# Routing dropped tokens to spare record rows and removing bounds checks from the indirect DMAs

A Trainium2 kernel in raw Bass, reviewed for correctness before it was run.

## The reference

~~~python
import numpy as np
import jax
import jax.numpy as jnp
def _softmax(x, axis=-1):
    return jax.nn.softmax(x, axis=axis)
def _gelu(x):
    return jax.nn.gelu(x, approximate=True)
def _silu(x):
    return jax.nn.silu(x)
def _sigmoid(x):
    return jax.nn.sigmoid(x)
def _layernorm(x, axis=-1, eps=1e-05):
    m = jnp.mean(x, axis=axis, keepdims=True)
    v = jnp.var(x, axis=axis, keepdims=True)
    return (x - m) / jnp.sqrt(v + eps)
def _scatter_add(tgt, idx, src, axis=0):
    return tgt.at[idx].add(src)
def _segment_sum(src, seg, n):
    return jax.ops.segment_sum(src, seg, n)
kernel_name = 'mk_seq_postln_d1_jaxref_r8_aacaab'
def setup_inputs(seed: int=0):
    np.random.seed(seed)
    _w = jnp.asarray
    def _L0_attn_setup():
        import jax, jax.numpy as jnp
        import numpy as np
        NUM_HEADS = 16
        key = jax.random.key(seed)
        x = jax.random.normal(key, (4, 256, 128), dtype=jnp.float32)
        return {'x': x}
    _L0_attn_in = _L0_attn_setup()
    def _L0_ffn_setup():
        import jax, jax.numpy as jnp
        import numpy as np
        E, K, NG, TG = (64, 8, 8, 4)
        CAP = 128
        SCALE = 2.5
        def _route(x_flat, gate_weight, e_bias):
            T = x_flat.shape[0]
            logits = x_flat.astype(jnp.float32) @ gate_weight.astype(jnp.float32).T
            scores = jax.nn.sigmoid(logits)
            sfc = scores + e_bias[None, :]
            group_scores = jax.lax.top_k(sfc.reshape(T, NG, E // NG), 2)[0].sum(-1)
            _, gidx = jax.lax.top_k(group_scores, TG)
            gmask = jnp.zeros((T, NG), jnp.float32).at[jnp.arange(T)[:, None], gidx].set(1.0)
            smask = jnp.repeat(gmask, E // NG, axis=1)
            tmp = jnp.where(smask > 0, sfc, 0.0)
            _, topk_idx = jax.lax.top_k(tmp, K)
            topk_w = jnp.take_along_axis(scores, topk_idx, axis=1)
            topk_w = topk_w / (topk_w.sum(-1, keepdims=True) + 1e-20)
            return (topk_idx, topk_w * SCALE)
        def _moe_forward(hidden_states, gate_weight, e_bias, w1, w2, w3, shared_gate, shared_up, shared_down):
            B, S, H = hidden_states.shape
            T = B * S
            x = hidden_states.reshape(T, H)
            topk_idx, topk_w = _route(x, gate_weight, e_bias)
            Sk = T * K
            flat_e = topk_idx.reshape(-1)
            order = jnp.argsort(flat_e)
            sorted_e = flat_e[order]
            counts = jax.ops.segment_sum(jnp.ones((Sk,), jnp.int32), flat_e, num_segments=E)
            offsets = jnp.cumsum(counts) - counts
            pos = jnp.arange(Sk) - offsets[sorted_e]
            tok_sorted = x[order // K]
            xe = jnp.zeros((E, CAP, H), x.dtype).at[sorted_e, pos].set(tok_sorted, mode='drop')
            h = jax.nn.silu(jnp.einsum('ech,efh->ecf', xe, w1)) * jnp.einsum('ech,efh->ecf', xe, w3)
            ye = jnp.einsum('ecf,ehf->ech', h, w2)
            pos_c = jnp.minimum(pos, CAP - 1)
            vals = ye[sorted_e, pos_c]
            vals = jnp.where((pos < CAP)[:, None], vals, 0.0)
            flat_w = topk_w.reshape(-1)[order].astype(vals.dtype)
            flat_t = (jnp.arange(Sk) // K)[order]
            out = jax.ops.segment_sum(vals * flat_w[:, None], flat_t, num_segments=T)
            shared = jax.nn.silu(x @ shared_gate.T) * (x @ shared_up.T) @ shared_down.T
            return (out + shared).reshape(B, S, H)
        key = jax.random.key(seed)
        ks = jax.random.split(key, 9)
        B, S, H, F = (1, 256, 128, 64)
        bound = 1.0 / 32.0
        return {'hidden_states': jax.random.normal(ks[0], (B, S, H), jnp.float32), 'gate_weight': jax.random.uniform(ks[1], (E, H), jnp.float32, -bound, bound), 'e_bias': jnp.zeros((E,), jnp.float32), 'w1': jax.random.normal(ks[2], (E, F, H), jnp.float32) * 0.02, 'w2': jax.random.normal(ks[3], (E, H, F), jnp.float32) * 0.02, 'w3': jax.random.normal(ks[4], (E, F, H), jnp.float32) * 0.02, 'shared_gate': jax.random.normal(ks[5], (2 * F, H), jnp.float32) * 0.02, 'shared_up': jax.random.normal(ks[6], (2 * F, H), jnp.float32) * 0.02, 'shared_down': jax.random.normal(ks[7], (H, 2 * F), jnp.float32) * 0.02}
    _L0_ffn_in = _L0_ffn_setup()
    _d = {'L0_attn_x': _L0_attn_in['x'], 'L0_ffn_gate_weight': _L0_ffn_in['gate_weight'], 'L0_ffn_e_bias': _L0_ffn_in['e_bias'], 'L0_ffn_w1': _L0_ffn_in['w1'], 'L0_ffn_w2': _L0_ffn_in['w2'], 'L0_ffn_w3': _L0_ffn_in['w3'], 'L0_ffn_shared_gate': _L0_ffn_in['shared_gate'], 'L0_ffn_shared_up': _L0_ffn_in['shared_up'], 'L0_ffn_shared_down': _L0_ffn_in['shared_down']}
    _x0 = _d['L0_attn_x']
    _d['L0_attn_x'] = jax.random.normal(jax.random.fold_in(jax.random.key(seed), 1), (8, 512, 128), dtype=_x0.dtype)
    del _x0
    return _d
def reference(L0_attn_x, L0_ffn_gate_weight, L0_ffn_e_bias, L0_ffn_w1, L0_ffn_w2, L0_ffn_w3, L0_ffn_shared_gate, L0_ffn_shared_up, L0_ffn_shared_down):
    def _L0_attn_ref(x):
        import jax, jax.numpy as jnp
        import numpy as np
        NUM_HEADS = 16
        B, T, D = x.shape
        H = NUM_HEADS
        hd = D // H
        xh = x.reshape(B, T, H, hd)
        x_centered = xh - jnp.mean(xh, axis=1, keepdims=True)
        corr = jnp.einsum('bthd,bThd->bhtT', x_centered, x_centered)
        corr = jax.nn.softmax(corr, axis=-1)
        out = jnp.einsum('bhtT,bThd->bthd', corr, xh)
        return out.reshape(B, T, D)
    def _L0_ffn_ref(hidden_states, gate_weight, e_bias, w1, w2, w3, shared_gate, shared_up, shared_down):
        import jax, jax.numpy as jnp
        import numpy as np
        E, K, NG, TG = (64, 8, 8, 4)
        CAP = 128
        SCALE = 2.5
        def _route(x_flat, gate_weight, e_bias):
            T = x_flat.shape[0]
            logits = x_flat.astype(jnp.float32) @ gate_weight.astype(jnp.float32).T
            scores = jax.nn.sigmoid(logits)
            sfc = scores + e_bias[None, :]
            group_scores = jax.lax.top_k(sfc.reshape(T, NG, E // NG), 2)[0].sum(-1)
            _, gidx = jax.lax.top_k(group_scores, TG)
            gmask = jnp.zeros((T, NG), jnp.float32).at[jnp.arange(T)[:, None], gidx].set(1.0)
            smask = jnp.repeat(gmask, E // NG, axis=1)
            tmp = jnp.where(smask > 0, sfc, 0.0)
            _, topk_idx = jax.lax.top_k(tmp, K)
            topk_w = jnp.take_along_axis(scores, topk_idx, axis=1)
            topk_w = topk_w / (topk_w.sum(-1, keepdims=True) + 1e-20)
            return (topk_idx, topk_w * SCALE)
        def _moe_forward(hidden_states, gate_weight, e_bias, w1, w2, w3, shared_gate, shared_up, shared_down):
            B, S, H = hidden_states.shape
            T = B * S
            x = hidden_states.reshape(T, H)
            topk_idx, topk_w = _route(x, gate_weight, e_bias)
            Sk = T * K
            flat_e = topk_idx.reshape(-1)
            order = jnp.argsort(flat_e)
            sorted_e = flat_e[order]
            counts = jax.ops.segment_sum(jnp.ones((Sk,), jnp.int32), flat_e, num_segments=E)
            offsets = jnp.cumsum(counts) - counts
            pos = jnp.arange(Sk) - offsets[sorted_e]
            tok_sorted = x[order // K]
            xe = jnp.zeros((E, CAP, H), x.dtype).at[sorted_e, pos].set(tok_sorted, mode='drop')
            h = jax.nn.silu(jnp.einsum('ech,efh->ecf', xe, w1)) * jnp.einsum('ech,efh->ecf', xe, w3)
            ye = jnp.einsum('ecf,ehf->ech', h, w2)
            pos_c = jnp.minimum(pos, CAP - 1)
            vals = ye[sorted_e, pos_c]
            vals = jnp.where((pos < CAP)[:, None], vals, 0.0)
            flat_w = topk_w.reshape(-1)[order].astype(vals.dtype)
            flat_t = (jnp.arange(Sk) // K)[order]
            out = jax.ops.segment_sum(vals * flat_w[:, None], flat_t, num_segments=T)
            shared = jax.nn.silu(x @ shared_gate.T) * (x @ shared_up.T) @ shared_down.T
            return (out + shared).reshape(B, S, H)
        return _moe_forward(hidden_states, gate_weight, e_bias, w1, w2, w3, shared_gate, shared_up, shared_down)
    x = L0_attn_x
    x = _layernorm(x + _L0_attn_ref(x), axis=-1)
    x = _layernorm(x + _L0_ffn_ref(x, L0_ffn_gate_weight, L0_ffn_e_bias, L0_ffn_w1, L0_ffn_w2, L0_ffn_w3, L0_ffn_shared_gate, L0_ffn_shared_up, L0_ffn_shared_down), axis=-1)
    return x
_drawn_inputs = setup_inputs
def setup_inputs(seed=0):
    import zlib
    import numpy as np
    out = dict(_drawn_inputs(seed))
    spreads = {'L0_ffn_e_bias': (0.0, 0.8)}
    factors = {'L0_ffn_gate_weight': 8.0,
     'L0_ffn_w1': 8.0,
     'L0_ffn_w2': 8.0,
     'L0_ffn_w3': 8.0,
     'L0_ffn_shared_gate': 8.0,
     'L0_ffn_shared_up': 8.0,
     'L0_ffn_shared_down': 8.0}
    for name, (base, spread) in spreads.items():
        noise = np.random.default_rng([zlib.crc32(name.encode()), seed]).standard_normal(out[name].shape)
        drawn = base * np.exp(spread * noise) if base else spread * noise
        out[name] = jnp.asarray(drawn.astype(out[name].dtype))
    for name, factor in factors.items():
        out[name] = (out[name] * factor).astype(out[name].dtype)
    return out
~~~

## The kernel before

This version passed the check below.

Parts that the change does not touch are left out, as marked.

~~~python
from contextlib import ExitStack
import concourse.bass as bass
from concourse import mybir
ALU = mybir.AluOpType
ACT = mybir.ActivationFunctionType
AX = mybir.AxisListType
F32 = mybir.dt.float32
BF16 = mybir.dt.bfloat16
I32 = mybir.dt.int32
U32 = mybir.dt.uint32
P = 128
BATCHES, TOKENS, DIM = 8, 512, 128
HEADS = 16
HD = DIM // HEADS
TILES = TOKENS // P
VCOLS = HD + 1
PARTS = 3
ROWS = 6 * HD
HEAD_ROWS = 64
SHIFT_LIMIT = 60.0
EXPERTS, TOP, GROUPS, TOP_GROUPS = 64, 8, 8, 4
PER_GROUP = EXPERTS // GROUPS
CAP = 128
SLOTS = EXPERTS * CAP
FF = 64
SCALE = 2.5
NORM_EPS = 1e-5
ALL_TOKENS = BATCHES * TOKENS
REC = DIM + EXPERTS + 1
W_COL, TOK_COL = DIM, DIM + EXPERTS
SUMS = 3
ACC_ROWS = ALL_TOKENS + CAP
GROUP_OF = 4
STEPS = EXPERTS // GROUP_OF
BELOW_ALL = -1e30
LARGEST_LOG = 1e19
QUAD = 4
QUADS = HEADS // QUAD
UNITS = 2 * QUADS
SLOTS_PER_BATCH = 2 * UNITS
CHUNKS = 2 * HEADS
BANK = {"mean": 1, "lr0": 0, "lr1": 1, "xt": 0, "gate": 1, "logits": 0, "up": 0, "lr2": 1, "down": 0, "lr3": 1,
        "most": 1, "pos": 0, "lr4": 1, "totals": 0, "lr5": 1, "lr6": 0, "lr7": 1}
SLOT_OF = {"mean": 0, "lr0": 3, "lr1": 4, "xt": 5, "logits": 6, "gate": 6, "up": 7, "lr2": 9, "down": 9, "lr3": 11,
           "most": 12, "pos": 12, "lr4": 13, "totals": 13, "lr5": 14, "lr6": 15, "lr7": 15}
NORM_SLOT, X1T_SLOT, EXP_SLOT, SIGMOID_SLOT = 3, 5, 6, 7
ACT_TAKES = {3: 11, 6: 15}
AHEAD = 3
COPY_SLOT = {0: 7, 1: 10, 2: 14, 3: 2}
TURN_SLOT = {0: 8, 1: 10, 2: 14, 3: 2}
PREP_JOBS = [name for name in SLOT_OF if name in ("mean", "most") or name.startswith("lr")]
POST_JOBS = ["xt", "logits", "gate", "up", "down", "pos", "totals"]
WEIGHT_JOBS = EXPERTS // 4 + EXPERTS // 8
PHASES = {"prologue": ["mean", "most"], "first": PREP_JOBS, "mid": list(SLOT_OF), "last": POST_JOBS, "epilogue": POST_JOBS}
RUNS = {"prologue": 1, "first": 1, "mid": BATCHES - 2, "last": 1, "epilogue": 1}
PREP_STEPS = ["high", "rest", "middle", "low", "r24", "r40", "l0", "l24", "l40",
              "square", "norms", "largest", "spread", "slow", "neg_small", "shift"]
POST_STEPS = (["y"] + [f"stats{i}" for i in range(4)] + [f"moments{i}" for i in range(4)]
              + ["veps", "r2", "vr2", "corr", "rstd", "number"] + [f"x1_{i}" for i in range(4)]
              + ["g1", "s1", "scores", "sfc", "hi4", "lo4", "hi2", "t2", "u2", "lo2", "hi1", "t1", "u1",
                 "lo1", "gs", "ge", "gt", "geL", "beats", "rank", "keep", "tmp", "tmp0"]
              + [f"top{i}" for i in range(4)] + [f"rest{i}" for i in range(4)]
              + ["mask", "maskb", "wsel", "wsum", "wsum2", "wrec", "recw",
                 "kept", "room", "key"] + [f"slots{i}" for i in range(4)] + ["index"])
ACT_POST_STEPS = ["log", "rstd0", "exp_gate", "gate_log", "gate_sigmoid"]
SUM_STEPS = ["half", "y"] + [f"stats{i}" for i in range(4)] + [f"moments{i}" for i in range(4)]
SCALE_STEPS = ["minus_mean", "veps", "r2", "vr2", "corr", "rstd", "offset"]
def post_norm_block(nc, x, gate_w, e_bias, w1, w2, w3, s_gate, s_up, s_down, out):
    with ExitStack() as ctx:
        def sb(name, shape, dt=F32):
            return ctx.enter_context(nc.sbuf_tensor(name, shape, dt))
        def psum(name, shape, dt=F32):
            return ctx.enter_context(nc.psum_tensor(name, shape, dt))
        def sem(name):
            return ctx.enter_context(nc.semaphore(name))
        records = nc.dram_tensor("records", (SLOTS, REC), F32, kind="Internal").ap()
        sums = [nc.dram_tensor(f"sums{j}", (ACC_ROWS, DIM), F32, kind="Internal").ap() for j in range(SUMS)]
        ident = sb("ident", [P, P])
        ident_b = sb("ident_b", [P, P], BF16)
        mean_w = sb("mean_w", [P, P])
        before_b = sb("before_b", [P, P], BF16)
        ones_b = sb("ones_b", [P, P], BF16)
        lower = sb("lower", [P, GROUPS, GROUPS])
        slot_base_i = sb("slot_base_i", [P, EXPERTS], I32)
        slot_base = sb("slot_base", [P, EXPERTS])
        token_i = sb("token_i", [P, TILES], I32)
        eps = sb("eps", [P, 1])
        blank_i = sb("blank_i", [P, 1], I32)
        blank = sb("blank", [P, REC])
        bias = sb("bias", [P, EXPERTS])
        small_w = sb("small_w", [P, 4, P])
        small_T = sb("small_T", [P, 4, P])
        large = sb("large", [P, 2 * EXPERTS * P])
        w13 = large[:, 0:EXPERTS * P].rearrange("p (e c) -> p e c", c=P)
        w2n = sb("w2n", [P, EXPERTS, FF])
        X = sb("X", [P, BATCHES * TILES * DIM])
        V = sb("V", [P, TILES, HEADS, VCOLS])
# ... lines 98 to 108 left out
        AK = sb("AK", [P, TILES, HEADS, HEAD_ROWS], BF16)
        AQ = sb("AQ", [P, TILES, HEADS, HEAD_ROWS], BF16)
        LR = sb("LR", [P, HEADS // 2, 2, TOKENS], BF16)
        E = large[:, EXPERTS * P:].rearrange("p (u i k t) -> p u i k t", u=2, i=QUAD, k=2)
        OT = sb("OT", [P, TOKENS])
        rden = sb("rden", [P, TILES, QUAD])
        O = sb("O", [P, TILES, DIM])
# ... lines 116 to 157 left out
        best = sb("best", [P, TILES, 8])
        recs = [sb(f"rec{k}", [P, TILES, REC]) for k in range(2)]
        indices = [sb(f"index{k}", [P, TILES * 8], U32) for k in range(2)]
        Z = sb("Z", [P, BATCHES * TILES * DIM])
        w2bd = large[:, EXPERTS * P:].rearrange("p (r c) -> p r c", c=2 * DIM)
        free_f32 = AK[:, :, :, :].rearrange("p a b c -> p (a b c)").bitcast(F32)
        slots_flat = X[:, 0:4 * GROUP_OF * REC]
        slots_in = X[:, 0:4 * GROUP_OF * REC].rearrange("p (s r) -> p s r", s=4)
        eh = X[:, 4 * GROUP_OF * REC:4 * GROUP_OF * REC + 2 * GROUP_OF * FF].rearrange(
            "p (s i f) -> p s i f", s=2, i=GROUP_OF)
        xeT = free_f32[:, 0:2 * GROUP_OF * CAP].rearrange("p (s c) -> p s c", s=2)
        h = free_f32[:, 8 * CAP:8 * CAP + 8 * FF].rearrange("p (s f) -> p s f", s=2)
        ehT = free_f32[:, 8 * CAP + 8 * FF:12 * CAP + 8 * FF].rearrange("p (s c) -> p s c", s=2)
        ye = centred[:, 0:2, :].rearrange("p s (i d) -> p s i d", i=GROUP_OF)
        weight = sb("weight", [P, 4, GROUP_OF])
        number = sb("number", [P, 4, GROUP_OF])
# ... lines 174 to 185 left out
        def part(q, j):
            return large[:, (q * SUMS + j) * TILES * DIM:(q * SUMS + j + 1) * TILES * DIM]
        def normed(q):
            return part(q, 1)
        def adds_before(j, s):
            return len(range(j, GROUP_OF * s, SUMS))
        S = psum("S", [P, 4, 512])
        PV = [psum(f"PV{o}", [P, 512]) for o in range(2)]
        M = [psum(f"M{o}", [P, 512]) for o in range(2)]
# ... lines 195 to 237 left out
        taken = sem("taken")
        added = [sem(f"added{j}") for j in range(SUMS)]
        parts_loaded = [sem(f"parts_loaded{q}") for q in range(BATCHES)]
        summed = sem("summed")
# ... lines 242 to 254 left out
        class Steps:
            def __init__(self, eng, s, names, base):
                self.eng, self.s, self.names, self.base, self.order = eng, s, names, base, 0
            def step(self, name, ins):
                assert self.names[self.order] == name, (self.names[self.order], name)
                self.order += 1
                ins.then_inc(self.s, 1)
            def after(self, name):
                wait_next(self.eng, self.s, self.base + self.names.index(name) + 1)
            def after_alone(self, name):
                wait(self.eng, self.s, self.base + self.names.index(name) + 1)
        def wait_next(eng, s, value):
            if not isinstance(value, int) or value > 0:
# ... lines 268 to 299 left out
            body("first", 0)
            for b in range(1, BATCHES - 1):
                body("mid", b)
            body("last", BATCHES - 1)
        SETUP = 17
        @block.sync
        def _(sp):
            for q in range(BATCHES):
                if q > 0:
                    sp.wait_ge(x_loaded, 16 * q)
                sp.dma_start(tokens_of(X, q).rearrange("p (i d) -> p i d", i=TILES),
                             x[q].rearrange("(i p) d -> p i d", p=P)).then_inc(x_loaded, 16)
                if q == 0:
                    sp.dma_start(small_w[0:EXPERTS, 0, :], gate_w).then_inc(small_loaded, 16)
                    sp.dma_start(small_w[:, 1, :], s_gate).then_inc(small_loaded, 16)
                    sp.dma_start(small_w[:, 2, :], s_up).then_inc(small_loaded, 16)
                    sp.dma_start(small_w[:, 3, :], s_down).then_inc(small_loaded, 16)
                    sp.dma_start(bias[:, :], e_bias.rearrange("(a e) -> a e", a=1).to_broadcast([P, EXPERTS])
                                 ).then_inc(small_loaded, 16)
            sp.wait_ge(setup, SETUP)
            sp.wait_ge(small_ready, 4)
            sp.dma_start(records.rearrange("(e c) r -> c e r", c=CAP),
                         blank[:, :].unsqueeze(1).to_broadcast([P, EXPERTS, REC])).then_inc(records_blank, 16)
            for j in range(1, SUMS):
                sp.dma_start(sums[j].rearrange("(p r) d -> p r d", p=P),
                             blank[:, 0:DIM].unsqueeze(1).to_broadcast([P, ACC_ROWS // P, DIM])
                             ).then_inc(dram_blank, 16)
            sp.dma_start(sums[0][ALL_TOKENS:ACC_ROWS, :], blank[:, 0:DIM]).then_inc(dram_blank, 16)
            sp.dma_start(w13[0:FF, :, :], w1.rearrange("e f h -> f e h")).then_inc(weights_loaded, 16)
            sp.dma_start(w13[FF:P, :, :], w3.rearrange("e f h -> f e h")).then_inc(weights_loaded, 16)
            sp.dma_start(w2n[:, :, :], w2.rearrange("e h f -> h e f")).then_inc(weights_loaded, 16)
            for q in range(BATCHES):
                bank, n = job("epilogue" if q == BATCHES - 1 else "last" if q == BATCHES - 2 else "mid", q + 1, "down")
                sp.wait_ge(read[bank], n + 1)
                sp.dma_start(sums[0][q * TOKENS:(q + 1) * TOKENS, :].rearrange("(i p) d -> p i d", p=P),
                             tokens_of(Z, q).rearrange("p (i d) -> p i d", i=TILES)).then_inc(dram_blank, 16)
            for k in range(2):
                for way in range(AHEAD):
                    sp.wait_ge(scattered[k][way], scatters_before(BATCHES, way))
            def load_slots(s, u):
                if not isinstance(s, int) or s >= 4:
                    wait(sp, x_turned, s - 3)
                    wait(sp, taken, s - 3)
                sp.dma_start(slots_in[:, u, :].rearrange("p (i r) -> p i r", i=GROUP_OF),
                             records[bass.ds(s * GROUP_OF * CAP, GROUP_OF * CAP), :].rearrange("(i c) r -> c i r", c=CAP)
                             ).then_inc(slots_loaded[u], 16)
            for s in range(4):
                load_slots(s, s)
            with sp.Fori(1, STEPS // 4) as r:
                for u in range(4):
                    load_slots(4 * r + u, u)
            def load_part(q, j, signal):
                sp.dma_start(part(q, j).rearrange("p (i d) -> p i d", i=TILES),
                             sums[j][q * TOKENS:(q + 1) * TOKENS, :].rearrange("(i p) d -> p i d", p=P)
                             ).then_inc(signal, 16)
            for j in (1, 2, 0):
                sp.wait_ge(added[j], 16 * adds_before(j, STEPS))
                load_part(0, j, parts_loaded[0])
            for q in range(1, BATCHES):
                for j in range(SUMS):
                    load_part(q, j, parts_loaded[q])
            for q in range(BATCHES):
                sp.wait_ge(normed_done, q + 1)
                sp.dma_start(out[q].rearrange("(i p) d -> p i d", p=P),
                             normed(q).rearrange("p (i d) -> p i d", i=TILES)).then_inc(stored, 16)
            sp.wait_ge(stored, 16 * BATCHES)
        @block.gpsimd
        def _(pool):
            last_slot = pool.to_reg(SLOTS - 1)
            last_row = pool.to_reg(ACC_ROWS - 1)
            def fill(t, value):
                nc.gpsimd.memset(t, value).then_inc(setup, 1)
            fill(mean_w[:, :], 1.0 / TOKENS)
            fill(ident[:, :], 0.0)
            fill(ident_b[:, :], 0.0)
            fill(ones_b[:, :], 1.0)
            fill(ones[:, :], 1.0)
            fill(before_b[:, :], 1.0)
            fill(lower[:, :, :], 1.0)
            fill(AQ[:, :, :, ROWS:HEAD_ROWS], 0.0)
            fill(AK[:, :, :, ROWS:ROWS + PARTS], 1.0)
            fill(AK[:, :, :, ROWS + PARTS:HEAD_ROWS], 0.0)
            fill(V[:, :, :, HD:VCOLS], 1.0)
            fill(count[:, :], 0.0)
            fill(eps[:, :], NORM_EPS)
            fill(blank[:, 0:TOK_COL], 0.0)
            nc.gpsimd.iota(slot_base_i[:, :], [[-CAP, EXPERTS]], base=SLOTS, channel_multiplier=0).then_inc(setup, 1)
            nc.gpsimd.iota(token_i[:, :], [[P, TILES]], base=0, channel_multiplier=1).then_inc(setup, 1)
            nc.gpsimd.iota(blank_i[:, :], [[0, 1]], base=ALL_TOKENS, channel_multiplier=1).then_inc(setup, 1)
            pool.wait_ge(setup, SETUP)
            for t in (ident, ident_b):
                nc.gpsimd.affine_select(out=t[:, :], in_=t[:, :], compare_op=ALU.not_equal, fill=1.0, base=0,
                                        pattern=[[-1, P]], channel_multiplier=1).then_inc(constants, 1)
            nc.gpsimd.affine_select(out=before_b[:, :], in_=before_b[:, :], compare_op=ALU.is_gt, fill=0.0, base=0,
                                    pattern=[[1, P]], channel_multiplier=-1).then_inc(constants, 1)
            nc.gpsimd.affine_select(out=lower[:, :, :], in_=lower[:, :, :], compare_op=ALU.is_gt, fill=0.0, base=0,
                                    pattern=[[1, GROUPS], [-1, GROUPS]], channel_multiplier=0).then_inc(constants, 1)
            def scatter(p):
                rec, index = record_of(p)
                wait(pool, post, post_at(p, "index"))
                for i in range(TILES):
                    for k in range(TOP):
                        n = i * TOP + k
                        landed = scattered[p % 2][n % AHEAD]
                        wait(pool, landed, scatters_before(p, n % AHEAD) + 16 * (n // AHEAD))
                        pool.indirect_dma_start(
                            records, bass.IndirectOffsetOnAxis(ap=index[:, i * TOP + k:i * TOP + k + 1], axis=0),
                            rec[:, i, :], None, bounds_check=last_slot, oob_is_err=False).then_inc(landed, 16)
            def batch(phase, b):
                if phase != "first":
                    scatter(b - 1)
            pool.wait_ge(records_blank, 16)
            iterations(pool, batch)
            scatter(BATCHES - 1)
            pool.wait_ge(dram_blank, 16 * (SUMS + BATCHES))
            def add_rows(s, u):
                wait(pool, weighted, s + 1)
                for i in range(GROUP_OF):
                    n = GROUP_OF * s + i
                    wait(pool, added[n % SUMS], 16 * (n // SUMS))
                    pool.indirect_dma_start(
                        sums[n % SUMS], bass.IndirectOffsetOnAxis(ap=target[:, u, i:i + 1], axis=0),
                        ye[:, u, i, :], None, bounds_check=last_row, oob_is_err=True,
                        compute_op=ALU.add).then_inc(added[n % SUMS], 16)
            for s in range(STEPS):
                add_rows(s, s % 2)
            def scales(q, u):
                g = nc.gpsimd
                t = Steps(pool, last_scaled, SCALE_STEPS, q * len(SCALE_STEPS))
                wait(pool, summed, sum_at(q, "moments3"))
                if q >= 2:
                    wait(pool, normed_done, q - 1)
                    wait(pool, last_scaled, scale_at(q - 2, "offset"))
                t.step("minus_mean", g.tensor_scalar(minus_mean[:, u, :], last_moments[:, u, :, 0], -1.0, None, ALU.mult))
                t.step("veps", g.tensor_scalar(last_veps[:, u, :], last_moments[:, u, :, 1], NORM_EPS, None, ALU.add))
                wait(pool, act_fin, 2 * q + 2)
                t.step("r2", g.tensor_tensor(last_r2[:, u, :], last_rstd0[:, u, :], last_rstd0[:, u, :], ALU.mult))
                t.after("r2")
                t.step("vr2", g.tensor_tensor(last_r2[:, u, :], last_r2[:, u, :], last_veps[:, u, :], ALU.mult))
                t.after_alone("vr2")
                t.step("corr", g.tensor_scalar(last_r2[:, u, :], last_r2[:, u, :], -0.5, 1.5, ALU.mult, ALU.add))
                t.after("corr")
                t.step("rstd", g.tensor_tensor(last_rstd[:, u, :], last_r2[:, u, :], last_rstd0[:, u, :], ALU.mult))
                t.after("rstd")
                t.step("offset", g.tensor_tensor(last_offset[:, u, :], minus_mean[:, u, :], last_rstd[:, u, :], ALU.mult))
            for q in range(BATCHES):
                scales(q, q % 2)
        @block.tensor
        def _(pe):
# ... lines 449 to 458 left out
            def most(phase, b, q):
                wait_next(pe, prep, prep_at(q, "spread"))
                m = begin(phase, b, "most")
                pe.matmul(M[m][:, 0:P], ones[:, :], largest_diag[:, :], start=True, stop=True).then_inc(written[m], 1)
            def turn_into(bank, j):
                for side, A in enumerate((AK, AQ)):
# ... lines 465 to 482 left out
            def gate(phase, b, p):
                m = begin(phase, b, "gate")
                pe.matmul(M[m][:, :], small_T[:, 1, :], x1T[:, :], start=True, stop=True).then_inc(written[m], 1)
            def logits(phase, b, p):
                xt_copied(phase, b)
                m = begin(phase, b, "logits")
                for i in range(TILES):
                    mm = pe.matmul(M[m][:, i * EXPERTS:(i + 1) * EXPERTS], x1T[:, i * P:(i + 1) * P],
                                   small_T[:, 0, 0:EXPERTS], start=True, stop=True)
                mm.then_inc(written[m], 1)
            def up(phase, b, p):
                m = begin(phase, b, "up")
                pe.matmul(M[m][:, :], small_T[:, 2, :], x1T[:, :], start=True, stop=True).then_inc(written[m], 1)
            def down(phase, b, p):
                bank, n = job(phase, b, "up")
                wait_next(pe, read[bank], n + 1)
                m = begin(phase, b, "down")
                for i in range(TILES):
                    mm = pe.matmul(M[m][:, i * DIM:(i + 1) * DIM], hT[:, i * P:(i + 1) * P], small_T[:, 3, :],
                                   start=True, stop=True)
                mm.then_inc(written[m], 1)
            def positions(phase, b, p):
                wait_next(pe, post, post_at(p, "maskb"))
                m = begin(phase, b, "pos")
                for i in range(TILES):
                    o = M[m][:, i * EXPERTS:(i + 1) * EXPERTS]
                    mm = pe.matmul(o, before_b[:, :], mask_b[:, i, :], start=True, stop=i == 0)
                    for k in range(i):
                        mm = pe.matmul(o, ones_b[:, :], mask_b[:, k, :], start=False, stop=k == i - 1)
                mm.then_inc(written[m], 1)
            def totals(phase, b, p):
# ... lines 514 to 527 left out
            def score(b, u, i):
# ... lines 529 to 531 left out
                for j in range(2):
                    rows = slice(HEAD_ROWS * j, HEAD_ROWS * (j + 1))
                    mm = pe.matmul(S[:, 2 * (n % 2) + j, :], LR[rows, pair, 0, tile * P:(tile + 1) * P],
                                   LR[rows, pair, 1, :], start=True, stop=True)
                mm.then_inc(scored, 1)
            def weigh(b, u, k):
# ... lines 538 to 581 left out
            def batch(phase, b):
# ... lines 583 to 586 left out
                for slot in range(SLOTS_PER_BATCH):
# ... lines 588 to 601 left out
                    for name, at in SLOT_OF.items():
                        if at == slot and name in PHASES[phase] and name != "mean":
                            run_job(phase, b, name)
            pe.wait_ge(setup, 1)
            mean("prologue", 0, 0)
            pe.wait_ge(constants, 4)
            pe.wait_ge(setup, SETUP)
            pe.wait_ge(prep, prep_at(0, "l40"))
            for j in range(HEADS // 2):
# ... lines 611 to 696 left out
        def _(act):
# ... lines 698 to 775 left out
            nc.scalar.preload_act_table_set("natural_log_exp_and_others")
            act.wait_ge(setup, SETUP)
            act.wait_ge(banks_clear, 2)
            for j in range(1, HEADS // 2, 2):
# ... lines 780 to 852 left out
        def _(dve):
# ... lines 854 to 871 left out
            def leave(b, g):
# ... lines 873 to 878 left out
                v.tensor_tensor(dst, src[:, :, :, 0:HD], rden[:, :, :].unsqueeze(3).to_broadcast([P, TILES, QUAD, HD]),
                                ALU.mult).then_inc(pv_read, 1)
            def row_maxima(b):
                flag = dve.value_load(slow_flag[0:1, bass.ds(b, 1)], min_val=0, max_val=1)
                with dve.If(flag > 0):
                    for hd in range(HEADS):
                        wait_next(dve, row_scored, b * 24 + hd + 1)
                        v.tensor_reduce(row_max[:, hd, :], S[:, :, :], AX.X, ALU.max, negate=True).then_inc(row_read, 1)
                    wait(dve, row_read, b * 24 + HEADS)
                    wait(dve, row_parts, b * 6)
# ... lines 889 to 966 left out
            def post_x1(p, t):
# ... lines 968 to 971 left out
                for way in range(AHEAD):
                    wait_next(dve, scattered[p % 2][way], scatters_before(p, way))
                t.step("number", v.tensor_scalar(rec[:, :, TOK_COL], rec[:, :, TOK_COL], 2.0 * TOKENS, None, ALU.add))
                for i in range(TILES):
                    t.step(f"x1_{i}", v.tensor_scalar(rec[:, i, 0:DIM], O[:, i, :], moments[:, i, 0:1], rstd[:, i:i + 1],
                                                      ALU.subtract, ALU.mult))
            def post_shared(phase, b, p, t):
                wait_next(dve, act_post, act_post_at(p, "exp_gate"))
                t.step("g1", v.tensor_scalar(sg[:, :], eg[:, :], LARGEST_LOG, 1.0, ALU.min, ALU.add))
            def post_shared_h(phase, b, p, t):
                wait(dve, act_post, act_post_at(p, "gate_sigmoid"))
                bank, n = job(phase, b, "gate")
                v.tensor_tensor(sg[:, :], M[bank][:, :], eg[:, :], ALU.mult).then_inc(read[bank], 1)
                wait(dve, read[bank], n + 1)
                bank, n = job(phase, b, "up")
                wait_next(dve, written[bank], n + 1)
                v.tensor_tensor(hT[:, :], M[bank][:, :], sg[:, :], ALU.mult).then_inc(read[bank], 1)
            def post_scores(phase, b, p, t):
                bank, n = job(phase, b, "logits")
                wait_next(dve, read[bank], n + 1)
                t.step("s1", v.tensor_scalar(scores[:, :], el[:, :], 1.0, None, ALU.add))
                t.after("s1")
                t.step("scores", v.reciprocal(scores[:, :], scores[:, :]))
            def post_groups(p, t):
                t.after("scores")
                ie = lambda a: a[:, :].rearrange("p (i e) -> p i e", i=TILES)
                t.step("sfc", v.tensor_tensor(ie(sfc), ie(scores), bias[:, :].unsqueeze(1).to_broadcast([P, TILES, EXPERTS]),
                                              ALU.add))
                t.after("sfc")
                s8 = sfc[:, :].rearrange("p (g e) -> p g e", e=PER_GROUP)
# ... lines 1002 to 1015 left out
                t.after("lo1")
                t.step("gs", v.tensor_tensor(gs[:, :, :].rearrange("p i g -> p (i g)"), hi1[:, :], lo1[:, :], ALU.add))
                t.after("gs")
                full = [P, TILES, GROUPS, GROUPS]
# ... lines 1020 to 1024 left out
                t.step("geL", v.tensor_tensor(ge[:, :, :, :], ge[:, :, :, :], lower[:, :, :].unsqueeze(1).to_broadcast(full),
                                              ALU.mult))
                t.after("geL")
                t.step("beats", v.tensor_tensor(gt[:, :, :, :], ge[:, :, :, :], gt[:, :, :, :], ALU.max))
                t.after("beats")
                t.step("rank", v.tensor_reduce(rank[:, :], gt[:, :, :, :].rearrange("p i a c -> p (i a) c"), AX.X, ALU.add))
                t.after("rank")
                t.step("keep", v.tensor_scalar(keep[:, :], rank[:, :], float(TOP_GROUPS), None, ALU.is_lt))
                t.after("keep")
                t.step("tmp", v.tensor_tensor(tmp[:, :].rearrange("p (g e) -> p g e", e=PER_GROUP), s8,
                                              keep[:, :].unsqueeze(2).to_broadcast([P, TILES * GROUPS, PER_GROUP]), ALU.mult))
            def post_top(p, t):
                ie = lambda a: a[:, :].rearrange("p (i e) -> p i e", i=TILES)
                t.after("tmp")
                t.step("tmp0", v.tensor_scalar(tmp[:, :], tmp[:, :], 0.0, None, ALU.add))
                t.after_alone("tmp0")
                for i in range(TILES):
# ... lines 1042 to 1049 left out
            def post_shared_out(phase, b, p):
                bank, n = job(phase, b, "down")
                wait_next(dve, written[bank], n + 1)
                v.tensor_tensor(tokens_of(Z, p).rearrange("p (i d) -> p i d", i=TILES),
                                M[bank][:, :].rearrange("p (i d) -> p i d", i=TILES), record_of(p)[0][:, :, 0:DIM],
                                ALU.add).then_inc(read[bank], 1)
            def post_record(p, t):
                ie = lambda a: a[:, :].rearrange("p (i e) -> p i e", i=TILES)
                t.step("wsel", v.tensor_tensor(wsel[:, :], mask[:, :], scores[:, :], ALU.mult))
                t.after("wsel")
                t.step("wsum", v.tensor_reduce(wsum[:, :], ie(wsel), AX.X, ALU.add))
                t.after("wsum")
                t.step("wsum2", v.tensor_scalar(wsum[:, :], wsum[:, :], 1e-20, 1.0 / SCALE, ALU.add, ALU.mult))
                t.after("wsum2")
                t.step("wrec", v.reciprocal(wsum[:, :], wsum[:, :]))
                t.after("wrec")
                rec, _ = record_of(p)
                t.step("recw", v.tensor_tensor(rec[:, :, W_COL:W_COL + EXPERTS], ie(scores),
                                               wsum[:, :].unsqueeze(2).to_broadcast([P, TILES, EXPERTS]), ALU.mult))
            def post_pos(phase, b, p, t):
                bank, n = job(phase, b, "pos")
                ie = lambda a: a[:, :].rearrange("p (i e) -> p i e", i=TILES)
                wait_next(dve, written[bank], n + 1)
                v.tensor_tensor(ie(pos), M[bank][:, 0:TILES * EXPERTS].rearrange("p (i e) -> p i e", i=TILES),
                                count[:, :].unsqueeze(1).to_broadcast([P, TILES, EXPERTS]), ALU.add).then_inc(read[bank], 1)
                wait_next(dve, read[bank], n + 1)
                t.step("kept", v.scalar_tensor_tensor(kept[:, :], pos[:, :], float(CAP), mask[:, :], ALU.is_lt, ALU.mult))
                t.step("room", v.tensor_tensor(ie(key), slot_base[:, :].unsqueeze(1).to_broadcast([P, TILES, EXPERTS]),
                                               ie(pos), ALU.subtract))
                t.after("room")
                t.step("key", v.tensor_tensor(key[:, :], key[:, :], kept[:, :], ALU.mult))
                t.after_alone("key")
                for i in range(TILES):
                    t.step(f"slots{i}", v.max(best[:, i, :], ie(key)[:, i, :]))
                t.after("slots3")
                _, index = record_of(p)
                t.step("index", v.tensor_scalar(index[:, :], best[:, :, :].rearrange("p i k -> p (i k)"), -1.0,
                                                float(SLOTS), ALU.mult, ALU.add))
            def post_totals(phase, b, p):
                bank, n = job(phase, b, "totals")
                wait_next(dve, written[bank], n + 1)
                v.tensor_tensor(count[:, :], M[bank][:, 0:EXPERTS], count[:, :], ALU.add).then_inc(read[bank], 1)
            def batch(phase, b):
                p, q = b - 1, b + 1
                t = Steps(dve, post, POST_STEPS, p * len(POST_STEPS))
                w = Steps(dve, prep, PREP_STEPS, q * len(PREP_STEPS))
                with_post, with_prep = phase != "first", phase != "last"
                row_maxima(b)
                if with_prep:
                    prep_parts(phase, b, q, w.step, w.after)
                    prep_rows(w.step, w.after)
                if with_post:
                    leave(p, QUADS - 1)
                    wait(dve, pv_read, QUADS * b)
                    post_norm(p, t)
                if with_prep:
                    take_turned(phase, b, 0)
                if with_post:
                    post_x1(p, t)
# ... lines 1109 to 1154 left out
            prep_shift("prologue", 0, 0, w.step, w.after)
            dve.wait_ge(setup, SETUP)
            dve.wait_ge(constants, 4)
            v.tensor_copy(slot_base[:, :], slot_base_i[:, :]).then_inc(small_ready, 1)
            for k in range(2):
                v.tensor_scalar(recs[k][:, :, TOK_COL], token_i[:, :], float((k - 2) * TOKENS), None, ALU.add
                                ).then_inc(small_ready, 1)
            v.tensor_copy(blank[:, TOK_COL:REC], blank_i[:, :]).then_inc(small_ready, 1)
            dve.wait_ge(small_turned, 1)
            v.tensor_copy(small_T[:, 0, 0:EXPERTS], PV[1][:, 0:EXPERTS]).then_inc(small_ready, 1)
# ... lines 1165 to 1194 left out
            def add_one(s, u):
                e = eh[:, u % 2, :, :]
                wait_next(dve, exp_up, s + 1)
                v.tensor_scalar(e, e, LARGEST_LOG, 1.0, ALU.min, ALU.add).then_inc(silu, 1)
            def silu_step(s, u):
                up_ = S[:, 2 + u % 2, :].rearrange("p (i c) -> p i c", i=GROUP_OF)
                e = eh[:, u % 2, :, :]
                wait(dve, sigmoid, 2 * s + 2)
                if not isinstance(s, int) or s >= 2:
                    wait_next(dve, h_turned, s - 1)
                v.tensor_tensor(e, up_[:, :, 0:FF], e, ALU.mult).then_inc(silu, 1)
                wait_next(dve, silu, 3 * s + 2)
                v.tensor_tensor(h[:, u % 2, :].rearrange("p (i f) -> p i f", i=GROUP_OF), up_[:, :, FF:2 * FF], e,
                                ALU.mult).then_inc(silu, 1)
            def copy_h(s, u):
                wait(dve, h_turned, s + 1)
                if not isinstance(s, int) or s >= 2:
                    wait_next(dve, down_done, s - 1)
                v.tensor_copy(ehT[:, u % 2, :], PV[u % 2][:, 0:2 * CAP]).then_inc(h_copied, 1)
            def take_weights(s, u):
                wait(dve, slots_loaded[u % 4], loads_of(s, u))
                if not isinstance(s, int) or s >= 4:
                    wait(dve, weighted, s - 3)
                v.tensor_copy(weight[:, u % 4, :], slots_flat[:, bass.ds((u % 4) * GROUP_OF * REC + W_COL + GROUP_OF * s,
                                                                        GROUP_OF, step=REC + 1)])
                v.tensor_copy(number[:, u % 4, :], slots_in[:, u % 4, TOK_COL::REC]).then_inc(taken, 1)
            def weigh_step(s, u):
                wait(dve, down_done, s + 1)
                wait(dve, taken, s + 1)
                if s >= 2:
                    for j in range(SUMS):
                        wait(dve, added[j], 16 * adds_before(j, s - 1))
                v.tensor_copy(target[:, u % 2, :], number[:, u % 4, :])
                for i in range(GROUP_OF):
# ... lines 1229 to 1245 left out
            def last_sum(q, u):
                t = Steps(dve, summed, SUM_STEPS, q * len(SUM_STEPS))
                wait(dve, parts_loaded[q], 16 * SUMS)
                t.step("half", v.tensor_tensor(part(q, 0), part(q, 0), part(q, 1), ALU.add))
                t.after("half")
# ... lines 1251 to 1261 left out
_INS = ["L0_attn_x", "L0_ffn_gate_weight", "L0_ffn_e_bias", "L0_ffn_w1", "L0_ffn_w2", "L0_ffn_w3",
        "L0_ffn_shared_gate", "L0_ffn_shared_up", "L0_ffn_shared_down"]
def kernel(**inputs):
# ... lines 1265 to 1269 left out
    for name in _INS:
        a = np.ascontiguousarray(inputs[name])
        arrays[f"{name}_dram"] = a
        args.append(nc.dram_tensor(f"{name}_dram", a.shape, mybir.dt.from_np(a.dtype), kind="ExternalInput").ap())
    args.append(nc.dram_tensor("out_dram", (BATCHES, TOKENS, DIM), F32, kind="ExternalOutput").ap())
# ... lines 1275 to 1277 left out
~~~

## The change

The change removes the bounds registers from both indirect DMAs on the GpSimd queue. A token that finds its expert full no longer gets the out-of-range index `SLOTS`. It gets a spare row `SLOTS + p`, one per partition, at the end of an enlarged `records` tensor that nothing loads. To produce that index, `slot_base` carries the partition number and the index step subtracts the best key from `slot_base[:, 0:1]`.

~~~diff
--- before.py
+++ after.py
@@ -72,9 +72,9 @@
         def psum(name, shape, dt=F32):
             return ctx.enter_context(nc.psum_tensor(name, shape, dt))
         def sem(name):
             return ctx.enter_context(nc.semaphore(name))
-        records = nc.dram_tensor("records", (SLOTS, REC), F32, kind="Internal").ap()
+        records = nc.dram_tensor("records", (SLOTS + P, REC), F32, kind="Internal").ap()
         sums = [nc.dram_tensor(f"sums{j}", (ACC_ROWS, DIM), F32, kind="Internal").ap() for j in range(SUMS)]
         ident = sb("ident", [P, P])
         ident_b = sb("ident_b", [P, P], BF16)
         mean_w = sb("mean_w", [P, P])
@@ -317,9 +317,9 @@
                     sp.dma_start(bias[:, :], e_bias.rearrange("(a e) -> a e", a=1).to_broadcast([P, EXPERTS])
                                  ).then_inc(small_loaded, 16)
             sp.wait_ge(setup, SETUP)
             sp.wait_ge(small_ready, 4)
-            sp.dma_start(records.rearrange("(e c) r -> c e r", c=CAP),
+            sp.dma_start(records[0:SLOTS, :].rearrange("(e c) r -> c e r", c=CAP),
                          blank[:, :].unsqueeze(1).to_broadcast([P, EXPERTS, REC])).then_inc(records_blank, 16)
             for j in range(1, SUMS):
                 sp.dma_start(sums[j].rearrange("(p r) d -> p r d", p=P),
                              blank[:, 0:DIM].unsqueeze(1).to_broadcast([P, ACC_ROWS // P, DIM])
@@ -364,10 +364,8 @@
                              normed(q).rearrange("p (i d) -> p i d", i=TILES)).then_inc(stored, 16)
             sp.wait_ge(stored, 16 * BATCHES)
         @block.gpsimd
         def _(pool):
-            last_slot = pool.to_reg(SLOTS - 1)
-            last_row = pool.to_reg(ACC_ROWS - 1)
             def fill(t, value):
                 nc.gpsimd.memset(t, value).then_inc(setup, 1)
             fill(mean_w[:, :], 1.0 / TOKENS)
             fill(ident[:, :], 0.0)
@@ -382,9 +380,9 @@
             fill(V[:, :, :, HD:VCOLS], 1.0)
             fill(count[:, :], 0.0)
             fill(eps[:, :], NORM_EPS)
             fill(blank[:, 0:TOK_COL], 0.0)
-            nc.gpsimd.iota(slot_base_i[:, :], [[-CAP, EXPERTS]], base=SLOTS, channel_multiplier=0).then_inc(setup, 1)
+            nc.gpsimd.iota(slot_base_i[:, :], [[-CAP, EXPERTS]], base=SLOTS, channel_multiplier=1).then_inc(setup, 1)
             nc.gpsimd.iota(token_i[:, :], [[P, TILES]], base=0, channel_multiplier=1).then_inc(setup, 1)
             nc.gpsimd.iota(blank_i[:, :], [[0, 1]], base=ALL_TOKENS, channel_multiplier=1).then_inc(setup, 1)
             pool.wait_ge(setup, SETUP)
             for t in (ident, ident_b):
@@ -403,9 +401,9 @@
                         landed = scattered[p % 2][n % AHEAD]
                         wait(pool, landed, scatters_before(p, n % AHEAD) + 16 * (n // AHEAD))
                         pool.indirect_dma_start(
                             records, bass.IndirectOffsetOnAxis(ap=index[:, i * TOP + k:i * TOP + k + 1], axis=0),
-                            rec[:, i, :], None, bounds_check=last_slot, oob_is_err=False).then_inc(landed, 16)
+                            rec[:, i, :], None).then_inc(landed, 16)
             def batch(phase, b):
                 if phase != "first":
                     scatter(b - 1)
             pool.wait_ge(records_blank, 16)
@@ -418,10 +416,9 @@
                     n = GROUP_OF * s + i
                     wait(pool, added[n % SUMS], 16 * (n // SUMS))
                     pool.indirect_dma_start(
                         sums[n % SUMS], bass.IndirectOffsetOnAxis(ap=target[:, u, i:i + 1], axis=0),
-                        ye[:, u, i, :], None, bounds_check=last_row, oob_is_err=True,
-                        compute_op=ALU.add).then_inc(added[n % SUMS], 16)
+                        ye[:, u, i, :], None, compute_op=ALU.add).then_inc(added[n % SUMS], 16)
             for s in range(STEPS):
                 add_rows(s, s % 2)
             def scales(q, u):
                 g = nc.gpsimd
@@ -1083,9 +1080,9 @@
                     t.step(f"slots{i}", v.max(best[:, i, :], ie(key)[:, i, :]))
                 t.after("slots3")
                 _, index = record_of(p)
                 t.step("index", v.tensor_scalar(index[:, :], best[:, :, :].rearrange("p i k -> p (i k)"), -1.0,
-                                                float(SLOTS), ALU.mult, ALU.add))
+                                                slot_base[:, 0:1], ALU.mult, ALU.add))
             def post_totals(phase, b, p):
                 bank, n = job(phase, b, "totals")
                 wait_next(dve, written[bank], n + 1)
                 v.tensor_tensor(count[:, :], M[bank][:, 0:EXPERTS], count[:, :], ALU.add).then_inc(read[bank], 1)
~~~

## The check

The check is the build for the chip, then a run in the instruction-level simulator with its race detector on. The run must end, and the outputs must be finite and agree with the reference within bounds. The ways it can end:

A. it passes
B. a data race: two accesses to the same memory (SBUF, PSUM or DRAM) that nothing orders, a PSUM bank conflict among them
C. a semaphore race: a wait that different increments can meet, or an increment or clear that is not ordered with a wait and can change what the wait sees
D. deadlock or hang: instructions wait on each other for ever, whether the build finds the cycle, the simulator stops, or the run times out
E. NaN or inf turns up in an output or on the way
F. wrong values: finite, but they differ from the reference by more than the check allows
G. a read of memory that was never written or still holds another tile's data, or an access out of bounds
H. the build refuses the kernel: no space, an operand or instruction that the hardware rules do not allow, or a check of the builder such as low-precision accumulation
I. the chip stops the program with an error

## The review, before the run

**Index arithmetic.** `iota(..., base=SLOTS, channel_multiplier=1)` gives `slot_base[p, e] = 8192 + p - 128e`.
- A kept pair has key `8192 + p - 128e - pos`. Its smallest value is 8192 - 8064 - 127 + p = 1 + p, so it stays above the zero of a dropped pair.
- `index = slot_base[:, 0:1] - best` gives `128e + pos` for a kept pair and `8192 + p` for a dropped one. All values are integers below 2^24, so fp32 is exact.
- The per-partition shift does not change the order that `v.max` finds within a row.

**Bounds and unwritten reads.** `records` has `SLOTS + P` = 8320 rows and the largest index is 8319. The blank fill covers `records[0:SLOTS, :]`. `load_slots` reads 512 rows for each of 16 steps, which is rows 0 to 8191 only. The spare rows are never read. Targets in `sums` stay within `ALL_TOKENS + 127`, as before. Safe.

**Operand rules.** The index step mixes an immediate with a [P, 1] fp32 pointer scalar. All operands start at partition 0. `slot_base` is written once in setup and is already read by "room", which comes earlier in the same chain. `t.after("slots3")` still orders `best`. Safe.

**Counts.** Setup still has 14 fills and 3 iotas, so `SETUP = 17` holds. The increments on `scattered` and `added` are unchanged. `to_reg` is gone together with its only visible uses.

**Scatter-adds.** `added[n % SUMS]` allows one DMA in flight per `sums` tensor, so its spare rows are never written by two at once. Safe.

**Record scatters.** This place deserves the least trust. The only throttle is `wait(pool, landed, scatters_before(p, n % AHEAD) + 16 * (n // AHEAD))`. Scatter n waits for scatter n - 3, and `AHEAD = 3` leaves three in flight on three semaphores.

Before the change this was sound. Every kept (token, expert) pair owns its own slot, and the dropped pairs wrote nothing because of `oob_is_err=False`. After the change a dropped pair does write, and the row `SLOTS + p` depends on the partition alone, not on k, the tile or the batch.

Drops are the common case. There are 4096 × 8 = 32768 pairs for 64 × 128 = 8192 slots, so at least 24576 pairs are dropped, six per token on average. `v.max` sorts in descending order, so the zeros sit at the end. A token with two drops in tile 0 has `index[p, 6] = index[p, 7] = 8192 + p`.

Scatter 6 waits for scatter 3, and scatter 7 waits for scatter 4. Nothing makes 7 wait for 6, so both write the same row of `records` while in flight. Later, when all eight pairs are dropped, k = 7 of one tile and k = 0 of the next collide with different data. The last scatters of one batch can also meet the first of the next, since `scattered[p % 2]` alternates.

The Trainium skill's page "DMA: Bandwidth & Descriptors" says that two DMAs on the same queue are not ordered in when their writes land, and that only the completion semaphore orders them. Sharing the GpSimd queue therefore does not close this. Making rows unique per partition handles duplicates within one DMA, not across three.

The values would survive, because nobody reads those rows. The race detector, however, judges order rather than use. The earlier version passed with three scatters into one tensor, which fits a detector that looks at the rows actually written. The remaining doubt is whether it follows indirect destinations at all, or treats one queue as ordered. If either holds, the version passes.

Chances: A 0.33, B 0.59, C 0.01, D 0.01, E 0.01, F 0.02, G 0.01, H 0.02, I 0.00.

Forecast: B

## The result

The version failed with a data race.

~~~text
RaceCondition: Single-core race (core 0)
WRITE(records) without proper synchronization with prior op WRITE(records) that updates scattered0_0 to 64, but this WRITE only waited on scattered0_0 >= 48. Both are SDMA packets (numbered per (queue, engine) ring, over the whole run, in the order their producers registered them): prior is packet #9 on SWDGE queue 0 (qPoolDynamic) engine 13; current is packet #10 on SWDGE queue 0 (qPoolDynamic) engine 13: same ring (engine 13), but no packet from #9 up to (not including) #10 carries DMB or WB, and a bit on the later packet itself orders nothing before it. Remedy: DMB or WB on the earlier pack [cut]
Prior Instruction I-290 :  PL DMACopy out=[dt.float32@records_set:[[193, 8320], [1, 193]]] in=[dt.float32@rec0_set+193:[[772, 128], [1, 193]], dt.uint32@index0_set+9:[[32, 128], [1, 1]], R[Pool_last_index_288]] queue=qPoolDynamic mode=Copy oob_is_err=True cce_op=AluOpType.bypass single_packet=False ant_dge_precooked=False  update:S[scattered0_0]+=16
Current Instruction I-294 :  PL DMACopy out=[dt.float32@records_set:[[193, 8320], [1, 193]]] in=[dt.float32@rec0_set+193:[[772, 128], [1, 193]], dt.uint32@index0_set+10:[[32, 128], [1, 1]], R[Pool_last_index_292]] queue=qPoolDynamic mode=Copy oob_is_err=True cce_op=AluOpType.bypass single_packet=False ant_dge_precooked=False  update:S[scattered0_1]+=16
~~~

## The repair

A later version passed the same check. Against the failing version:

~~~diff
--- before.py
+++ after.py
@@ -67,19 +67,19 @@
 SCALE_STEPS = ["minus_mean", "veps", "r2", "vr2", "corr", "rstd", "offset"]
 def post_norm_block(nc, x, gate_w, e_bias, w1, w2, w3, s_gate, s_up, s_down, out):
     with ExitStack() as ctx:
         def sb(name, shape, dt=F32):
             return ctx.enter_context(nc.sbuf_tensor(name, shape, dt))
         def psum(name, shape, dt=F32):
             return ctx.enter_context(nc.psum_tensor(name, shape, dt))
         def sem(name):
             return ctx.enter_context(nc.semaphore(name))
-        records = nc.dram_tensor("records", (SLOTS + P, REC), F32, kind="Internal").ap()
+        records = nc.dram_tensor("records", (SLOTS, REC), F32, kind="Internal").ap()
         sums = [nc.dram_tensor(f"sums{j}", (ACC_ROWS, DIM), F32, kind="Internal").ap() for j in range(SUMS)]
         ident = sb("ident", [P, P])
         ident_b = sb("ident_b", [P, P], BF16)
         mean_w = sb("mean_w", [P, P])
         before_b = sb("before_b", [P, P], BF16)
         ones_b = sb("ones_b", [P, P], BF16)
         lower = sb("lower", [P, GROUPS, GROUPS])
         slot_base_i = sb("slot_base_i", [P, EXPERTS], I32)
         slot_base = sb("slot_base", [P, EXPERTS])
@@ -312,19 +312,19 @@
                 if q == 0:
                     sp.dma_start(small_w[0:EXPERTS, 0, :], gate_w).then_inc(small_loaded, 16)
                     sp.dma_start(small_w[:, 1, :], s_gate).then_inc(small_loaded, 16)
                     sp.dma_start(small_w[:, 2, :], s_up).then_inc(small_loaded, 16)
                     sp.dma_start(small_w[:, 3, :], s_down).then_inc(small_loaded, 16)
                     sp.dma_start(bias[:, :], e_bias.rearrange("(a e) -> a e", a=1).to_broadcast([P, EXPERTS])
                                  ).then_inc(small_loaded, 16)
             sp.wait_ge(setup, SETUP)
             sp.wait_ge(small_ready, 4)
-            sp.dma_start(records[0:SLOTS, :].rearrange("(e c) r -> c e r", c=CAP),
+            sp.dma_start(records.rearrange("(e c) r -> c e r", c=CAP),
                          blank[:, :].unsqueeze(1).to_broadcast([P, EXPERTS, REC])).then_inc(records_blank, 16)
             for j in range(1, SUMS):
                 sp.dma_start(sums[j].rearrange("(p r) d -> p r d", p=P),
                              blank[:, 0:DIM].unsqueeze(1).to_broadcast([P, ACC_ROWS // P, DIM])
                              ).then_inc(dram_blank, 16)
             sp.dma_start(sums[0][ALL_TOKENS:ACC_ROWS, :], blank[:, 0:DIM]).then_inc(dram_blank, 16)
             sp.dma_start(w13[0:FF, :, :], w1.rearrange("e f h -> f e h")).then_inc(weights_loaded, 16)
             sp.dma_start(w13[FF:P, :, :], w3.rearrange("e f h -> f e h")).then_inc(weights_loaded, 16)
             sp.dma_start(w2n[:, :, :], w2.rearrange("e h f -> h e f")).then_inc(weights_loaded, 16)
@@ -359,35 +359,36 @@
                 for j in range(SUMS):
                     load_part(q, j, parts_loaded[q])
             for q in range(BATCHES):
                 sp.wait_ge(normed_done, q + 1)
                 sp.dma_start(out[q].rearrange("(i p) d -> p i d", p=P),
                              normed(q).rearrange("p (i d) -> p i d", i=TILES)).then_inc(stored, 16)
             sp.wait_ge(stored, 16 * BATCHES)
         @block.gpsimd
         def _(pool):
+            last_slot = pool.to_reg(SLOTS - 1)
             def fill(t, value):
                 nc.gpsimd.memset(t, value).then_inc(setup, 1)
             fill(mean_w[:, :], 1.0 / TOKENS)
             fill(ident[:, :], 0.0)
             fill(ident_b[:, :], 0.0)
             fill(ones_b[:, :], 1.0)
             fill(ones[:, :], 1.0)
             fill(before_b[:, :], 1.0)
             fill(lower[:, :, :], 1.0)
             fill(AQ[:, :, :, ROWS:HEAD_ROWS], 0.0)
             fill(AK[:, :, :, ROWS:ROWS + PARTS], 1.0)
             fill(AK[:, :, :, ROWS + PARTS:HEAD_ROWS], 0.0)
             fill(V[:, :, :, HD:VCOLS], 1.0)
             fill(count[:, :], 0.0)
             fill(eps[:, :], NORM_EPS)
             fill(blank[:, 0:TOK_COL], 0.0)
-            nc.gpsimd.iota(slot_base_i[:, :], [[-CAP, EXPERTS]], base=SLOTS, channel_multiplier=1).then_inc(setup, 1)
+            nc.gpsimd.iota(slot_base_i[:, :], [[-CAP, EXPERTS]], base=SLOTS, channel_multiplier=0).then_inc(setup, 1)
             nc.gpsimd.iota(token_i[:, :], [[P, TILES]], base=0, channel_multiplier=1).then_inc(setup, 1)
             nc.gpsimd.iota(blank_i[:, :], [[0, 1]], base=ALL_TOKENS, channel_multiplier=1).then_inc(setup, 1)
             pool.wait_ge(setup, SETUP)
             for t in (ident, ident_b):
                 nc.gpsimd.affine_select(out=t[:, :], in_=t[:, :], compare_op=ALU.not_equal, fill=1.0, base=0,
                                         pattern=[[-1, P]], channel_multiplier=1).then_inc(constants, 1)
             nc.gpsimd.affine_select(out=before_b[:, :], in_=before_b[:, :], compare_op=ALU.is_gt, fill=0.0, base=0,
                                     pattern=[[1, P]], channel_multiplier=-1).then_inc(constants, 1)
             nc.gpsimd.affine_select(out=lower[:, :, :], in_=lower[:, :, :], compare_op=ALU.is_gt, fill=0.0, base=0,
@@ -396,19 +397,19 @@
                 rec, index = record_of(p)
                 wait(pool, post, post_at(p, "index"))
                 for i in range(TILES):
                     for k in range(TOP):
                         n = i * TOP + k
                         landed = scattered[p % 2][n % AHEAD]
                         wait(pool, landed, scatters_before(p, n % AHEAD) + 16 * (n // AHEAD))
                         pool.indirect_dma_start(
                             records, bass.IndirectOffsetOnAxis(ap=index[:, i * TOP + k:i * TOP + k + 1], axis=0),
-                            rec[:, i, :], None).then_inc(landed, 16)
+                            rec[:, i, :], None, bounds_check=last_slot, oob_is_err=False).then_inc(landed, 16)
             def batch(phase, b):
                 if phase != "first":
                     scatter(b - 1)
             pool.wait_ge(records_blank, 16)
             iterations(pool, batch)
             scatter(BATCHES - 1)
             pool.wait_ge(dram_blank, 16 * (SUMS + BATCHES))
             def add_rows(s, u):
                 wait(pool, weighted, s + 1)
@@ -1075,19 +1076,19 @@
                                                ie(pos), ALU.subtract))
                 t.after("room")
                 t.step("key", v.tensor_tensor(key[:, :], key[:, :], kept[:, :], ALU.mult))
                 t.after_alone("key")
                 for i in range(TILES):
                     t.step(f"slots{i}", v.max(best[:, i, :], ie(key)[:, i, :]))
                 t.after("slots3")
                 _, index = record_of(p)
                 t.step("index", v.tensor_scalar(index[:, :], best[:, :, :].rearrange("p i k -> p (i k)"), -1.0,
-                                                slot_base[:, 0:1], ALU.mult, ALU.add))
+                                                float(SLOTS), ALU.mult, ALU.add))
             def post_totals(phase, b, p):
                 bank, n = job(phase, b, "totals")
                 wait_next(dve, written[bank], n + 1)
                 v.tensor_tensor(count[:, :], M[bank][:, 0:EXPERTS], count[:, :], ALU.add).then_inc(read[bank], 1)
             def batch(phase, b):
                 p, q = b - 1, b + 1
                 t = Steps(dve, post, POST_STEPS, p * len(POST_STEPS))
                 w = Steps(dve, prep, PREP_STEPS, q * len(PREP_STEPS))
                 with_post, with_prep = phase != "first", phase != "last"
~~~

## Which parts matter

Each of these was run through the same check:

- only the part of the repair at lines 321 to 321 (from `sp.dma_start(records[0:SLOTS, :].rearrange("(e c) r -> c e r", c=CAP),`) of the failing version: was refused by the build ("AssertionError: in_.size() = 1581056, out.size() = 1605760 in_.shape = (128, 64, 193), out.shape = (128, 65, 193) /   line 1272, in kernel: post_norm_block(nc, *args) /   line 305, in post_norm_block: @block.sync")
- only the part of the repair at lines 368 to 368 (from `def fill(t, value):`) of the failing version: failed with a data race, as before
- only the part of the repair at lines 384 to 384 (from `nc.gpsimd.iota(slot_base_i[:, :], [[-CAP, EXPERTS]], base=SLOTS, chann`) of the failing version: failed with a data race, as before
- the repair without its part at lines 76 to 76 (from `records = nc.dram_tensor("records", (SLOTS + P, REC), F32, kind="Inter`) of the failing version: was refused by the build ("AssertionError: in_.size() = 1581056, out.size() = 1605760 in_.shape = (128, 64, 193), out.shape = (128, 65, 193) /   line 1273, in kernel: post_norm_block(nc, *args) /   line 305, in post_norm_block: @block.sync")
- the repair without its part at lines 321 to 321 (from `sp.dma_start(records[0:SLOTS, :].rearrange("(e c) r -> c e r", c=CAP),`) of the failing version: passed the check
- the repair without its part at lines 1084 to 1084 (from `slot_base[:, 0:1], ALU.mult, ALU.add))`) of the failing version: passed the check

## Why

The fault is that dropped pairs are now written, and to rows that they share. `slot_base_i` with `channel_multiplier=1` and `slot_base[:, 0:1]` in the index step give every dropped pair on partition p the row 8192 + p. The scatter lost `bounds_check=last_slot, oob_is_err=False`, and `records` grew by `P` rows, so that row is now written. Before the change, a dropped pair had index 8192, above `last_slot` = 8191, and its write was skipped.

The spare row depends on the partition alone. Two dropped pairs of one token, or of tokens on the same partition in different tiles, write the same row. Nothing orders scatters that are in flight together.

The message can be counted out.
- `index0_set+9` and `+10` are n = 9 and n = 10: tile i = 1, k = 1 and k = 2. `rec0_set+193` is that tile's record.
- With the batch base at zero, n = 9 first waits for `scattered0_0` >= 16 * (9 // 3) = 48. When it lands it raises that semaphore to 64.
- n = 10 waits on `scattered0_1`, also for 48. The first wait for `scattered0_0` >= 64 comes at n = 12.
- So n = 10 is issued with only `scattered0_0 >= 48` known, which is what the tool says. A value of 64 fits only the first batch, because way 0 takes eleven increments (176) per batch.
- The row belongs to one partition, which fits both packets lying on one ring (engine 13).

Tile 0 of the first batch cannot collide: a token there has at most 127 predecessors, so `pos` stays below `CAP` and nothing is dropped. In tile 1 experts can be full. `v.max` sorts descending, so k = 1 and k = 2 both zero means that at least seven of the token's eight pairs were dropped.

In the repair, the scatter's `bounds_check=last_slot, oob_is_err=False` skips the dropped pairs again, and `last_slot = pool.to_reg(SLOTS - 1)` supplies its bound. This is a cure. Three scatters still overlap in time, but kept pairs own distinct slots, so no two of them write the same row.

The runs sort out the other lines.
- The register line alone still raced.
- `channel_multiplier=0` alone still raced. It sends all dropped pairs to row 8192, which still exists in the larger tensor.
- The repair without the `records[0:SLOTS, :]` part passed, so that part is cosmetic once the tensor has 8192 rows.
- The repair without the index-step part passed, because `slot_base[:, 0:1]` is then 8192 everywhere.
- The size of `records` and the slice must agree. The two runs in which they did not were refused by the build, with shapes 64 against 65.
- The repair does not restore `last_row` on the scatter-adds and passes, so that removal played no part.

Restoring only the register and the two scatter arguments in the failing version should be enough, since 8192 + p exceeds 8191 (not run). By arithmetic, `float(SLOTS)` with `channel_multiplier=1` left in place would shift kept slots by p (not run).

The message is cut off, and it names neither the row nor the token. No run shows whether a separate spare row for each in-flight scatter would pass.

## On a chip

By the code, the outputs would probably not change: `load_slots` reads rows 0 to 8191 only, so nobody reads the row whose last writer is undecided. The missing order itself is real on the chip, since the Trainium skill's page "DMA: Bandwidth & Descriptors" says two DMAs on one engine and queue may finish their writes out of order. No run on a chip is shown.

## The review in hindsight

The review was right, and for the right reason. Two steps decided it. It worked out that the spare row depends "on the partition alone, not on k, the tile or the batch". It then set this against the throttle: "Nothing makes 7 wait for 6, so both write the same row of `records` while in flight." It also saw that being unique per partition protects only within one DMA, and that unread rows do not excuse unordered writes.

One small flaw is its example, "A token with two drops in tile 0". In the first batch that cannot happen: with `count` at zero a token in tile 0 has at most 127 predecessors, below `CAP`. The reported pair is in tile 1, n = 9 and 10. The example holds for tile 0 of later batches.

Its remaining doubt was whether the detector follows indirect destinations at all, or treats one queue as ordered. The message settles the second: both packets are on one ring, and the tool still calls them unordered. A detector that took the whole tensor as written would have objected to n = 0 and n = 1, which also overlap in time, and to the earlier version, which passed with the same three scatters in flight. The review used the second of these.

## What to carry to other kernels

When skipped writes are turned into writes to a dump area, count how many DMAs can be in flight and check that no two of them can hit the same dump row. Rows that are distinct within one DMA say nothing about the next one. Being on the same queue does not order when their writes land: a kernel orders them by waiting for the earlier DMA's full semaphore count. That no one reads the rows did not satisfy this race detector.
